# A change to a kernel

A Trainium2 kernel in Tile for eight cores. Each change is traced through the code before it is run; then its result is given, and at the end why.

## The inputs

From the reference program:

~~~python
kernel_name = 'mk_metaformer_d1_conv_nchw512_42a2f5'
~~~

The reference program's inputs, by name, type and shape, before any split over the cores:

~~~text
x: bfloat16 [16, 512, 32, 32]
L0_conv_w_qkv: bfloat16 [1536, 512]
L0_conv_w_proj: bfloat16 [512, 512]
L0_conv_b_proj: bfloat16 [512]
L0_ffn_fc1_w: bfloat16 [2048, 512]
L0_ffn_fc1_b: bfloat16 [2048]
L0_ffn_fc2_w: bfloat16 [256, 2048]
L0_ffn_fc2_b: bfloat16 [256]
~~~

## The kernel

This version passes the check below. Lines that stand in the diff are not repeated here, as marked.

~~~python
# ... lines 1 to 3 stand in the diff
from concourse.libnrt import ArmIdentity, get_dma_mask_from_physical
from concourse.masks import make_identity
F32 = mybir.dt.float32
BF = mybir.dt.bfloat16
AF = mybir.ActivationFunctionType
OP = mybir.AluOpType
AX = mybir.AxisListType
ENG = mybir.EngineType
CORES = ("core_a", "core_b", "hbm")
C = 512
N = 1024
NCH = 2
CT = N // NCH
CF = CT // 2
def input_shard_spec():
    return {
        "x": (CORES, None, None, None),
        "L0_conv_w_proj": (CORES, None),
        "L0_ffn_fc1_w": (CORES, None),
        "L0_ffn_fc2_w": (None, CORES),
    }
def _interp_tables():
    pos = np.linspace(0.0, 1.0, C, dtype=np.float32) * np.float32(C // 2 - 1)
    i0 = np.clip(np.floor(pos).astype(np.int32), 0, C // 2 - 2)
    w = (pos - i0).astype(np.float32)
    wa = w.copy()
    wb = (1.0 - w).astype(np.float32)
    wa[0], wb[0] = 1.0, 0.0
    wa[C - 1], wb[C - 1] = 0.0, 1.0
    return np.broadcast_to(np.stack([wa, wb])[None], (128, 2, C)).copy()
def kernel(tc, ins, outs):
    nc = tc.nc
    out = outs[0].rearrange("b (p k) h w -> b p k (h w)", k=4)
    xin = ins["x"].rearrange("b (p k) h w -> b p k (h w)", k=4)
# ... lines 38 to 88 stand in the diff
                nc.vector.tensor_scalar(wn[:, t], wn[:, t], rm[:], None, OP.subtract)
            pt = pa.tile([128, 4, 2, 128], BF, name="a")
            for j in range(2):
                for k in range(4):
                    nc.tensor.transpose(pt[:, k, j], wn[:, 2 * g + j, k::4], ident[:])
            dst = wT[:, :, 256 * g:256 * g + 256]
            src = pt[:].rearrange("p k j d -> p k (j d)")
            if g % 2 == 0:
# ... lines 97 to 137 stand in the diff
        def w2T(h, m):
            o = 512 + ((h % 2) * 2 + m) * 128
# ... lines 140 to 296 stand in the diff
~~~

## The check

Each version is built for the chip and then run in the instruction-level simulator with its race detector on. The run must end, and the outputs must be finite and agree with the reference within bounds. A version can fail by a data race, a semaphore race, a deadlock, NaN or inf, wrong values, a read of memory that it has not written, or a refusal by the build. The simulator fills memory that was never written with NaN and refuses most reads of bytes that still belong to an earlier tile. Tile gives a tile its slot at its first write; tiles of one tag take their slots in the order in which the code first writes them, while other ready work may be reordered; a deadlock over slots is found when the kernel is built.

## Change 1, to the kernel above

~~~diff
--- before.py
+++ after.py
@@ -1,3 +1,4 @@
+from contextlib import ExitStack
 import numpy as np
 import concourse.bass as bass
 from concourse import mybir
@@ -38,51 +39,56 @@
     groups = [list(range(8))]
     phys = {ArmIdentity(i, n=128).logical: ArmIdentity(i, n=128).pa for i in range(128)}
     tabs = nc.inline_tensor(_interp_tables(), name="interp_tab")
-    stage = nc.dram_tensor("stage", [7 * 2 * NCH, 128, 4 * CT], BF)
+    stage = nc.dram_tensor("stage", [7 * NCH, 128, 4 * CT], BF)
     with (
         tc.sbuf_pool(name="const", bufs=1) as cp,
         tc.sbuf_pool(name="big", bufs=1) as bp,
         tc.sbuf_pool(name="work", bufs=2) as wp,
-        tc.psum_pool(name="pa", bufs=3) as pa,
-        tc.psum_pool(name="pk", bufs=1) as pk,
-        tc.psum_pool(name="psm", bufs=1) as psm,
+        tc.psum_pool(name="pa", bufs=4) as pa,
+        tc.psum_pool(name="pk", bufs=2) as pk,
     ):
-        wn = cp.tile([128, 12, C], BF, name="wn")
+        bstack = ExitStack()
+        sp = bstack.enter_context(tc.sbuf_pool(name="startup", bufs=1))
+        wn = sp.tile([128, 12, C], BF, name="wn")
         wq = ins["L0_conv_w_qkv"].rearrange("(t p) c -> p t c", p=128)
         xt = [bp.tile([128, 4, N], BF, name=f"xt{b}") for b in range(2)]
         nc.sync.dma_start(out=wn[:, 0:4], in_=wq[:, 0:4])
-        nc.scalar.dma_start(out=xt[0][:], in_=xin[0])
+        nc.scalar.dma_start(out=xt[0][:, :, 0:512], in_=xin[0][:, :, 0:512])
         nc.sync.dma_start(out=wn[:, 8:12], in_=wq[:, 8:12])
+        nc.scalar.dma_start(out=xt[0][:, :, 512:1024], in_=xin[0][:, :, 512:1024])
         nc.sync.dma_start(out=wn[:, 4:8], in_=wq[:, 4:8])
-        f1n = cp.tile([128, 2, C], BF, name="f1n")
+        f1n = sp.tile([128, 2, C], BF, name="f1n")
         nc.sync.dma_start(out=f1n[:], in_=ins["L0_ffn_fc1_w"].rearrange("(t p) c -> p t c", p=128))
-        f2n = cp.tile([128, 2, 256], BF, name="f2n")
+        tab = sp.tile([128, 2, C], F32, name="tab")
+        nc.sync.dma_start(out=tab[:], in_=tabs[:])
+        f2n = sp.tile([128, 2, 256], BF, name="f2n")
         nc.sync.dma_start(out=f2n[:], in_=ins["L0_ffn_fc2_w"].rearrange("(p m) h -> p m h", m=2))
-        pjn = cp.tile([64, C], BF, name="pjn")
+        pjn = sp.tile([64, C], BF, name="pjn")
         nc.sync.dma_start(out=pjn[:], in_=ins["L0_conv_w_proj"][:, :])
-        tab = cp.tile([128, 2, C], F32, name="tab")
-        nc.sync.dma_start(out=tab[:], in_=tabs[:])
         bpj = cp.tile([128, 4], BF, name="bpj")
         nc.sync.dma_start(out=bpj[:], in_=ins["L0_conv_b_proj"].rearrange("(p k) -> p k", k=4))
         b1n = cp.tile([16, 128], BF, name="b1n")
         nc.sync.dma_start(out=b1n[:], in_=ins["L0_ffn_fc1_b"].rearrange("(m p) -> m p", p=128))
         b2n = cp.tile([128, 2], BF, name="b2n")
         nc.sync.dma_start(out=b2n[:], in_=ins["L0_ffn_fc2_b"].rearrange("(p m) -> p m", m=2))
-        nc.scalar.dma_start(out=xt[1][:], in_=xin[1])
+        nc.sync.dma_start(out=xt[1][:], in_=xin[1])
         ident = cp.tile([128, 128], BF, name="ident")
         make_identity(nc, ident[:])
         ones = cp.tile([128, 128], BF, name="ones")
         nc.gpsimd.memset(ones[:], 1.0)
         mhalf = cp.tile([128, 8], F32, name="mhalf")
         nc.gpsimd.memset(mhalf[:], -0.5)
+        bd = [cp.tile([128, 4, 128], BF, name=f"bd{b}") for b in range(2)]
+        for b in range(2):
+            nc.gpsimd.memset(bd[b][:], 0.0)
         wT = cp.tile([128, 4, 3 * C], BF, name="wT")
         rs = cp.tile([128, 12], F32, name="rs")
-        for g in (0, 1, 4, 5, 2, 3):
+        def wprep(g):
             for t in (2 * g, 2 * g + 1):
                 if t % 2 == 0:
                     nc.vector.tensor_reduce(rs[:, t:t + 1], wn[:, t], AX.X, OP.add)
                 else:
-                    junk = wp.tile([128, C], BF, name="junk")
+                    junk = sp.tile([128, C], BF, name="junk", bufs=2)
                     nc.scalar.activation(junk[:], wn[:, t], AF.Copy, accum_out=rs[:, t:t + 1])
                 rm = wp.tile([128, 1], F32, name="rm")
                 nc.vector.tensor_scalar(rm[:], rs[:, t:t + 1], 1.0 / C, None, OP.mult)
@@ -97,41 +103,60 @@
                 nc.vector.tensor_copy(dst, src)
             else:
                 nc.scalar.copy(dst, src)
-        mine = cp.tile([128, 1280], BF, name="mine")
+        mine = sp.tile([128, 1280], BF, name="mine")
         every = cp.tile([128, 8, 1280], BF, name="every")
-        fA = cp.tile([128, 2, C + 2], F32, name="fA")
-        fB = cp.tile([128, 2, C + 2], F32, name="fB")
-        w1 = cp.tile([128, 2, 256], F32, name="w1")
-        w1b = cp.tile([128, 2, 256], BF, name="w1b")
-        nc.gpsimd.memset(fA[:, :, 0:1], 0.0)
-        nc.gpsimd.memset(fB[:, :, C:C + 1], 0.0)
-        for t in range(2):
-            nc.gpsimd.tensor_tensor(fA[:, t, 1:C + 1], f1n[:, t], tab[:, 0], OP.mult)
-            nc.gpsimd.tensor_tensor(fB[:, t, 0:C], f1n[:, t], tab[:, 1], OP.mult)
-        nc.gpsimd.tensor_tensor(w1[:], fA[:, :, 0:C:2], fA[:, :, 1:C:2], OP.add)
-        nc.gpsimd.tensor_tensor(w1[:], w1[:], fB[:, :, 1:C:2], OP.add)
-        nc.gpsimd.tensor_tensor(w1[:], w1[:], fB[:, :, 2:C + 2:2], OP.add)
-        f1s = cp.tile([128, 2], F32, name="f1s")
-        nc.vector.tensor_reduce(f1s[:], w1[:], AX.X, OP.add)
-        f1m = cp.tile([128, 2], F32, name="f1m")
-        nc.vector.tensor_scalar(f1m[:], f1s[:], 1.0 / 256, None, OP.mult)
-        for t in range(2):
-            nc.vector.tensor_scalar(w1b[:, t], w1[:, t], f1m[:, t:t + 1], 0.5, OP.subtract, OP.mult)
-        pw = pa.tile([128, 1024], BF, name="a")
-        for t in range(2):
-            for j in range(2):
-                o = (t * 2 + j) * 128
-                nc.tensor.transpose(pw[:, o:o + 128], w1b[:, t, j::2], ident[:])
-                nc.tensor.transpose(pw[:, 512 + o:512 + o + 128], f2n[:, j, 128 * t:128 * t + 128], ident[:])
-        nc.vector.tensor_copy(mine[:, 0:512], pw[:, 0:512])
-        nc.vector.tensor_scalar(mine[:, 512:1024], pw[:, 512:1024], 0.5, None, OP.mult)
-        pw2 = pa.tile([128, 4, 64], BF, name="a")
-        for k in range(4):
-            nc.tensor.transpose(pw2[:, k], pjn[:, 128 * k:128 * k + 128], ident[0:64, 0:64])
-        nc.vector.tensor_copy(mine[:, 1024:1280], pw2[:].rearrange("p k o -> p (k o)"))
-        with tc.collective(replica_groups=groups, shared_outs=[every[:]], sems=1) as cc:
-            inc = cc.remote_dma_broadcast_einops(every[:], mine[:], remote_sem=cc.sems[0], repeat="R p f -> S p R f")
-            cc.wait_inc(cc.sems[0], inc, acquire=[every[:]])
+        pm = cp.tile([128, 128], BF, name="pm")
+        qid = cp.tile([128, 128], BF, name="qid")
+        b1 = cp.tile([128, 16], F32, name="b1")
+        b2 = cp.tile([128, 2], F32, name="b2")
+        bp32 = cp.tile([128, 4], F32, name="bp32")
+        def shared_prep():
+            fA = sp.tile([128, 2, C + 2], F32, name="fA")
+            fB = sp.tile([128, 2, C + 2], F32, name="fB")
+            w1 = sp.tile([128, 2, 256], F32, name="w1")
+            w1b = sp.tile([128, 2, 256], BF, name="w1b")
+            nc.gpsimd.memset(fA[:, :, 0:1], 0.0)
+            nc.gpsimd.memset(fB[:, :, C:C + 1], 0.0)
+            for t in range(2):
+                nc.gpsimd.tensor_tensor(fA[:, t, 1:C + 1], f1n[:, t], tab[:, 0], OP.mult)
+                nc.gpsimd.tensor_tensor(fB[:, t, 0:C], f1n[:, t], tab[:, 1], OP.mult)
+            nc.gpsimd.tensor_tensor(w1[:], fA[:, :, 0:C:2], fA[:, :, 1:C:2], OP.add)
+            nc.gpsimd.tensor_tensor(w1[:], w1[:], fB[:, :, 1:C:2], OP.add)
+            nc.gpsimd.tensor_tensor(w1[:], w1[:], fB[:, :, 2:C + 2:2], OP.add)
+            f1s = sp.tile([128, 2], F32, name="f1s")
+            nc.vector.tensor_reduce(f1s[:], w1[:], AX.X, OP.add)
+            f1m = sp.tile([128, 2], F32, name="f1m")
+            nc.vector.tensor_scalar(f1m[:], f1s[:], 1.0 / 256, None, OP.mult)
+            for t in range(2):
+                nc.vector.tensor_scalar(w1b[:, t], w1[:, t], f1m[:, t:t + 1], 0.5, OP.subtract, OP.mult)
+            return w1b
+        def shared_gather(w1b):
+            pw = pa.tile([128, 1024], BF, name="a")
+            for t in range(2):
+                for j in range(2):
+                    o = (t * 2 + j) * 128
+                    nc.tensor.transpose(pw[:, o:o + 128], w1b[:, t, j::2], ident[:])
+                    nc.tensor.transpose(pw[:, 512 + o:512 + o + 128], f2n[:, j, 128 * t:128 * t + 128], ident[:])
+            nc.vector.tensor_copy(mine[:, 0:512], pw[:, 0:512])
+            nc.vector.tensor_scalar(mine[:, 512:1024], pw[:, 512:1024], 0.5, None, OP.mult)
+            pw2 = pa.tile([128, 4, 64], BF, name="a")
+            for k in range(4):
+                nc.tensor.transpose(pw2[:, k], pjn[:, 128 * k:128 * k + 128], ident[0:64, 0:64])
+            nc.vector.tensor_copy(mine[:, 1024:1280], pw2[:].rearrange("p k o -> p (k o)"))
+            with tc.collective(replica_groups=groups, shared_outs=[every[:]], sems=1) as cc:
+                inc = cc.remote_dma_broadcast_einops(every[:], mine[:], remote_sem=cc.sems[0], repeat="R p f -> S p R f")
+                cc.wait_inc(cc.sems[0], inc, acquire=[every[:]])
+            pb = pa.tile([128, 16], BF, name="a")
+            nc.tensor.transpose(pb[:], b1n[:], ident[0:16, 0:16])
+            nc.vector.tensor_copy(b1[:], pb[:])
+            nc.vector.tensor_scalar(b2[:], b2n[:], 0.5, None, OP.mult)
+            nc.vector.tensor_copy(bp32[:], bpj[:])
+            iv = ident[:].rearrange("p (f t) -> p f t", t=2)
+            pv = pm[:].rearrange("p (f t) -> p f t", t=2)
+            nc.vector.tensor_tensor(pv[:, :, 0:1], iv[:, :, 0:1], iv[:, :, 1:2], OP.subtract)
+            nc.vector.tensor_tensor(pv[:, :, 1:2], iv[:, :, 1:2], iv[:, :, 0:1], OP.subtract)
+            nc.vector.tensor_scalar(pm[:], pm[:], 0.5, None, OP.mult)
+            nc.vector.tensor_scalar(qid[:], ident[:], -0.25, None, OP.mult)
         def w1T(h, j):
             o = ((h % 2) * 2 + j) * 128
             return every[:, h // 2, o:o + 128]
@@ -140,157 +165,304 @@
             return every[:, h // 2, o:o + 128]
         def pjT(pair):
             return every[:, :, 1024 + 64 * pair:1024 + 64 * pair + 64]
-        pb = psm.tile([128, 16], BF, name="sm")
-        nc.tensor.transpose(pb[:], b1n[:], ident[0:16, 0:16])
-        b1 = cp.tile([128, 16], F32, name="b1")
-        nc.vector.tensor_copy(b1[:], pb[:])
-        b2 = cp.tile([128, 2], F32, name="b2")
-        nc.vector.tensor_scalar(b2[:], b2n[:], 0.5, None, OP.mult)
-        bp32 = cp.tile([128, 4], F32, name="bp32")
-        nc.vector.tensor_copy(bp32[:], bpj[:])
-        def ln_stats(src, nt, eps, tagp):
-            sq = wp.tile([128, 4, nt * 128], BF, name=f"sq{tagp}", bufs=1)
-            for k in range(4):
-                nc.scalar.activation(sq[:, k], src[:, k], AF.Square)
-            st = psm.tile([128, 2, nt], F32, name="sm")
-            for i, s in enumerate((src, sq)):
-                for t in range(nt):
-                    for k in range(4):
-                        nc.tensor.matmul(st[:, i, t:t + 1], lhsT=s[:, k, 128 * t:128 * t + 128],
-                                         rhs=ones[:, 0:1], start=k == 0, stop=k == 3)
-            mv = wp.tile([128, 2, nt], F32, name=f"mv{tagp}")
+        def rsqrt_small(st, eps, tag):
+            mv = wp.tile([128, 2, 4], F32, name=f"mv{tag}")
             nc.vector.tensor_scalar(mv[:], st[:], 1.0 / C, None, OP.mult)
-            var = wp.tile([128, nt], F32, name=f"var{tagp}")
+            var = wp.tile([128, 4], F32, name=f"var{tag}")
             nc.vector.tensor_tensor(var[:], mv[:, 0], mv[:, 0], OP.mult)
             nc.vector.tensor_tensor(var[:], mv[:, 1], var[:], OP.subtract)
             nc.vector.tensor_scalar(var[:], var[:], 0.0, eps, OP.max, OP.add)
-            r = wp.tile([128, nt], F32, name=f"r{tagp}")
-            nc.gpsimd.tensor_tensor(r[:], var[:], mhalf[:, 0:nt], OP.pow)
+            r = wp.tile([128, 4], F32, name=f"r{tag}", bufs=4)
+            nc.gpsimd.tensor_tensor(r[:], var[:], mhalf[:, 0:4], OP.pow)
             return r, mv
-        def bcast(vec, nt, tagp):
-            pbt = pa.tile([128, nt * 128], F32, name="a")
-            for t in range(nt):
-                dg = wp.tile([128, 128], BF, name="dg", bufs=4)
-                nc.vector.tensor_scalar(dg[:], ident[:], vec[:, t:t + 1], None, OP.mult)
-                nc.tensor.matmul(pbt[:, 128 * t:128 * t + 128], lhsT=ones[:], rhs=dg[:], start=True, stop=True)
-            sb = wp.tile([128, nt * 128], BF, name=f"bc{tagp}")
-            nc.scalar.copy(sb[:], pbt[:])
-            return sb
-        with tc.collective(replica_groups=groups, shared_outs=[stage[:]], sems=2 * NCH) as cs:
-            for b in range(2):
-                x = xt[b]
-                r1, _ = ln_stats(x, 8, 1e-6, "a")
-                rb = [bcast(r1[:, 4 * i:4 * i + 4], 4, "r1") for i in range(2)]
-                xr = bp.tile([128, 4, N], BF, name="xr")
-                for i in range(2):
-                    s = slice(512 * i, 512 * i + 512)
-                    nc.vector.tensor_tensor(xr[:, :, s], x[:, :, s], rb[i][:].unsqueeze(1).to_broadcast([128, 4, 512]), OP.mult)
-                qe = bp.tile([128, 8, 512], BF, name="qe")
-                vs = bp.tile([128, 8, 512], BF, name="vs")
+        r1 = {}
+        xrt = {}
+        def ln1(b, i):
+            s = slice(512 * i, 512 * i + 512)
+            sq = wp.tile([128, 4, 512], BF, name="sq", bufs=2)
+            if b == 0:
+                nc.scalar.activation(sq[:, 0:2], xt[b][:, 0:2, s], AF.Square)
+                nc.vector.tensor_tensor(sq[:, 2:4], xt[b][:, 2:4, s], xt[b][:, 2:4, s], OP.mult)
+            else:
+                nc.scalar.activation(sq[:], xt[b][:, :, s], AF.Square)
+            st = pa.tile([128, 2, 4], F32, name="a")
+            for t in range(4):
+                for k in range(4):
+                    nc.tensor.matmul(st[:, 0, t:t + 1], lhsT=xt[b][:, k, 512 * i + 128 * t:512 * i + 128 * t + 128],
+                                     rhs=ones[:, 0:1], start=k == 0, stop=k == 3)
+            for t in range(4):
+                for k in range(4):
+                    nc.tensor.matmul(st[:, 1, t:t + 1], lhsT=sq[:, k, 128 * t:128 * t + 128],
+                                     rhs=ones[:, 0:1], start=k == 0, stop=k == 3)
+            r1[b, i], _ = rsqrt_small(st, 1e-6, "a")
+        def rb1(b, i):
+            r = r1[b, i]
+            rh = wp.tile([128, 4], BF, name="rh")
+            nc.vector.tensor_copy(rh[:], r[:])
+            rl = wp.tile([128, 4], F32, name="rl")
+            nc.vector.tensor_tensor(rl[:], r[:], rh[:], OP.subtract)
+            pbt = pa.tile([128, 512], F32, name="a")
+            for t in range(4):
+                dg = wp.tile([128, 2, 128], BF, name="dg", bufs=4)
+                nc.vector.tensor_scalar(dg[:, 0], ident[:], r[:, t:t + 1], None, OP.mult)
+                nc.vector.tensor_scalar(dg[:, 1], ident[:], rl[:, t:t + 1], None, OP.mult)
+                nc.tensor.matmul(pbt[:, 128 * t:128 * t + 128], lhsT=ones[:], rhs=dg[:, 0], start=True, stop=False)
+                nc.tensor.matmul(pbt[:, 128 * t:128 * t + 128], lhsT=ones[:], rhs=dg[:, 1], start=False, stop=True)
+            if i == 0:
+                xrt[b] = bp.tile([128, 4, N], BF, name="xr")
+            s = slice(512 * i, 512 * i + 512)
+            if b == 0:
+                for k in (0, 2):
+                    nc.vector.tensor_tensor(xrt[b][:, k:k + 2, s], xt[b][:, k:k + 2, s], pbt[:].unsqueeze(1).to_broadcast([128, 2, 512]), OP.mult)
+            else:
+                rbs = wp.tile([128, 512], F32, name="rbs")
+                nc.scalar.copy(rbs[:], pbt[:])
+                for k in range(4):
+                    nc.gpsimd.tensor_tensor(xrt[b][:, k, s], xt[b][:, k, s], rbs[:], OP.mult)
+        qe, vs, ke, ks, qsd, vtd, we = {}, {}, {}, {}, {}, {}, {}
+        def T(b, t):
+            x = xt[b]
+            if t == 0:
+                qe[b] = bp.tile([128, 8, 512], BF, name="qe")
+                vs[b] = bp.tile([128, 8, 512], BF, name="vs")
+            xs = [x[:, k, 128 * t:128 * t + 128] for k in range(4)]
+            qp = pa.tile([128, 8, 64], F32, name="a")
+            for k in range(4):
+                nc.tensor.matmul(qp[:].rearrange("p h c -> p (h c)"), lhsT=xs[k], rhs=wT[:, k, 0:512], start=k == 0, stop=k == 3)
+            vp = pa.tile([128, 512], F32, name="a")
+            for k in range(4):
+                nc.tensor.matmul(vp[:], lhsT=xs[k], rhs=wT[:, k, 1024:1536], start=k == 0, stop=k == 3)
+            mx = wp.tile([128, 8], F32, name="mx")
+            nc.vector.tensor_reduce(mx[:], qp[:], AX.X, OP.max)
+            qs = wp.tile([128, 8, 64], F32, name="qs", bufs=5)
+            nc.vector.tensor_tensor(qs[:], qp[:], mx[:].unsqueeze(2).to_broadcast([128, 8, 64]), OP.subtract)
+            vt = wp.tile([128, 512], BF, name="vt", bufs=5)
+            nc.scalar.activation(vt[:], vp[:], AF.Copy, scale=r1[b, t // 4][:, t % 4:t % 4 + 1])
+            qsd[b, t], vtd[b, t] = qs, vt
+        def E(b, t):
+            nc.scalar.activation(qe[b][:, t], qsd[b, t][:].rearrange("p h c -> p (h c)"), AF.Exp, scale=r1[b, t // 4][:, t % 4:t % 4 + 1])
+            sm = wp.tile([128, 8], F32, name="sm_")
+            nc.vector.tensor_reduce(sm[:], qe[b][:, t].rearrange("p (h c) -> p h c", h=8), AX.X, OP.add)
+            nc.vector.reciprocal(sm[:], sm[:])
+            nc.gpsimd.tensor_tensor(vs[b][:, t].rearrange("p (h c) -> p h c", h=8), vtd[b, t][:].rearrange("p (h c) -> p h c", h=8),
+                                    sm[:].unsqueeze(2).to_broadcast([128, 8, 64]), OP.mult)
+        def K(b, m):
+            if m == 0:
+                ke[b] = bp.tile([128, 4, N], BF, name="ke", bufs=2)
+                ks[b] = wp.tile([128, 4], F32, name="ks")
+            kp = pk.tile([128, N], F32, name="k")
+            for i in range(2):
+                for k in range(4):
+                    nc.tensor.matmul(kp[:, 512 * i:512 * i + 512], lhsT=wT[:, k, 512 + 128 * m:640 + 128 * m],
+                                     rhs=xrt[b][:, k, 512 * i:512 * i + 512], start=k == 0, stop=k == 3)
+            km = wp.tile([128, 1], F32, name="km")
+            nc.vector.tensor_reduce(km[:], kp[:], AX.X, OP.max, negate=True)
+            nc.scalar.activation(ke[b][:, m], kp[:], AF.Exp, bias=km[:], accum_out=ks[b][:, m:m + 1])
+        def QV(b):
+            qv = pa.tile([128, 4, 128], F32, name="a")
+            for m in range(4):
                 for t in range(8):
-                    xs = [x[:, k, 128 * t:128 * t + 128] for k in range(4)]
-                    qp = pa.tile([128, 8, 64], F32, name="a")
-                    for k in range(4):
-                        nc.tensor.matmul(qp[:].rearrange("p h c -> p (h c)"), lhsT=xs[k], rhs=wT[:, k, 0:512], start=k == 0, stop=k == 3)
-                    vp = pa.tile([128, 8, 64], F32, name="a")
-                    for k in range(4):
-                        nc.tensor.matmul(vp[:].rearrange("p h c -> p (h c)"), lhsT=xs[k], rhs=wT[:, k, 1024:1536], start=k == 0, stop=k == 3)
-                    mx = wp.tile([128, 8], F32, name="mx")
-                    nc.vector.tensor_reduce(mx[:], qp[:], AX.X, OP.max)
-                    qs = wp.tile([128, 8, 64], F32, name="qs")
-                    nc.vector.tensor_tensor(qs[:], qp[:], mx[:].unsqueeze(2).to_broadcast([128, 8, 64]), OP.subtract)
-                    nc.scalar.activation(qe[:, t], qs[:].rearrange("p h c -> p (h c)"), AF.Exp, scale=r1[:, t:t + 1])
-                    sm = wp.tile([128, 8], F32, name="sm_")
-                    nc.vector.tensor_reduce(sm[:], qe[:, t].rearrange("p (h c) -> p h c", h=8), AX.X, OP.add)
-                    nc.vector.reciprocal(sm[:], sm[:])
-                    nc.vector.tensor_scalar(sm[:], sm[:], r1[:, t:t + 1], None, OP.mult)
-                    nc.vector.tensor_tensor(vs[:, t].rearrange("p (h c) -> p h c", h=8), vp[:], sm[:].unsqueeze(2).to_broadcast([128, 8, 64]), OP.mult)
-                ke = bp.tile([128, 4, N], BF, name="ke")
-                ks = wp.tile([128, 4], F32, name="ks")
+                    nc.tensor.matmul(qv[:, m], lhsT=qe[b][:, t, 128 * m:128 * m + 128], rhs=vs[b][:, t, 128 * m:128 * m + 128],
+                                     start=t == 0, stop=t == 7)
+            nc.vector.tensor_copy(bd[b][0:64, :, 0:64], qv[0:64, :, 0:64])
+            nc.vector.tensor_copy(bd[b][64:128, :, 64:128], qv[64:128, :, 64:128])
+        def WE(b):
+            rk = wp.tile([128, 4], F32, name="rk")
+            nc.vector.reciprocal(rk[:], ks[b][:])
+            we[b] = wp.tile([128, 4, 4, 128], BF, name="we")
+            for m in range(4):
+                wep = pa.tile([128, 8, 64], F32, name="a")
+                nc.tensor.matmul(wep[:], lhsT=bd[b][:, m], rhs=pjT(m), start=True, stop=True)
+                src = wep[:].rearrange("d r o -> d (r o)").rearrange("d (p m) -> d m p", m=4)
+                if m % 2:
+                    nc.scalar.activation(we[b][:, m], src, AF.Copy, scale=rk[:, m:m + 1])
+                else:
+                    nc.vector.tensor_scalar(we[b][:, m], src, rk[:, m:m + 1], None, OP.mult)
+        s2d, sqd, r2d, mrd, lld, based, ecd = {}, {}, {}, {}, {}, {}, {}
+        def Y(b, ch):
+            n0 = ch * CT
+            tt = xt[b][:, :, n0:n0 + CT]
+            sq = wp.tile([128, 4, CT], BF, name="sq", bufs=2)
+            for mt in range(4):
+                yp = pa.tile([128, CT], F32, name="a")
                 for m in range(4):
-                    kp = pk.tile([128, N], F32, name="k")
-                    for i in range(2):
-                        for k in range(4):
-                            nc.tensor.matmul(kp[:, 512 * i:512 * i + 512], lhsT=wT[:, k, 512 + 128 * m:640 + 128 * m],
-                                             rhs=xr[:, k, 512 * i:512 * i + 512], start=k == 0, stop=k == 3)
-                    km = wp.tile([128, 1], F32, name="km")
-                    nc.vector.tensor_reduce(km[:], kp[:], AX.X, OP.max, negate=True)
-                    nc.scalar.activation(ke[:, m], kp[:], AF.Exp, bias=km[:], accum_out=ks[:, m:m + 1])
-                rk = wp.tile([128, 4], F32, name="rk")
-                nc.vector.reciprocal(rk[:], ks[:])
-                qv = pa.tile([128, 4, 128], F32, name="a")
-                for m in range(4):
-                    for t in range(8):
-                        nc.tensor.matmul(qv[:, m], lhsT=qe[:, t, 128 * m:128 * m + 128], rhs=vs[:, t, 128 * m:128 * m + 128],
-                                         start=t == 0, stop=t == 7)
-                bd = wp.tile([128, 4, 128], BF, name="bd")
-                nc.gpsimd.memset(bd[:], 0.0)
-                nc.vector.tensor_copy(bd[0:64, :, 0:64], qv[0:64, :, 0:64])
-                nc.vector.tensor_copy(bd[64:128, :, 64:128], qv[64:128, :, 64:128])
-                we = wp.tile([128, 4, 4, 128], BF, name="we")
-                for m in range(4):
-                    wep = pa.tile([128, 8, 64], F32, name="a")
-                    nc.tensor.matmul(wep[:], lhsT=bd[:, m], rhs=pjT(m), start=True, stop=True)
-                    nc.scalar.activation(we[:, m], wep[:].rearrange("d r o -> d (r o)").rearrange("d (p m) -> d m p", m=4), AF.Copy, scale=rk[:, m:m + 1])
-                for ch in range(NCH):
-                    n0 = ch * CT
-                    tt = bp.tile([128, 4, CT], BF, name="tt", bufs=2)
-                    for mt in range(4):
-                        yp = pa.tile([128, CT], F32, name="a")
-                        for m in range(4):
-                            nc.tensor.matmul(yp[:], lhsT=we[:, m, mt], rhs=ke[:, m, n0:n0 + CT], start=m == 0, stop=m == 3)
-                        nc.vector.scalar_tensor_tensor(tt[:, mt], yp[:], bp32[:, mt:mt + 1], x[:, mt, n0:n0 + CT], OP.add, OP.add)
-                    r2, mv2 = ln_stats(tt, 4, 1e-5, "b")
-                    mr = wp.tile([128, 4], F32, name="mr")
-                    nc.vector.tensor_tensor(mr[:], mv2[:, 0], r2[:], OP.mult)
-                    r2b = bcast(r2, 4, "r2")
-                    mrb = bcast(mr, 4, "mr")
-                    u = wp.tile([128, 4, CT], BF, name="u", bufs=1)
-                    nc.vector.tensor_tensor(u[:], tt[:], r2b[:].unsqueeze(1).to_broadcast([128, 4, CT]), OP.mult)
-                    s2 = wp.tile([128, 2, CT], BF, name="s2", bufs=1)
-                    nc.vector.tensor_tensor(s2[:], u[:, 0::2], u[:, 1::2], OP.add)
-                    ll = wp.tile([128, 2, CF], BF, name="ll")
-                    nc.vector.tensor_tensor(ll[:], s2[:, :, 0::2], s2[:, :, 1::2], OP.add)
-                    nc.gpsimd.tensor_tensor(tt[:], tt[:], u[:], OP.add)
-                    ms = wp.tile([128, CF], F32, name="ms")
-                    nc.vector.tensor_tensor(ms[:], mrb[:, 0::2], mrb[:, 1::2], OP.add)
-                    dd = wp.tile([128, 2, CF], F32, name="dd")
-                    for j in range(2):
-                        nc.vector.scalar_tensor_tensor(dd[:, j], ll[:, j], -0.5, ms[:], OP.mult, OP.add)
-                        nc.vector.tensor_scalar(dd[:, j], dd[:, j], 0.5, b2[:, j:j + 1], OP.mult, OP.add)
-                    ht = wp.tile([128, 16, CF], BF, name="ht", bufs=1)
-                    fo = pk.tile([128, 2, 512], F32, name="fo")
-                    for h in range(16):
-                        hp = pa.tile([128, CF], F32, name="a")
-                        for j in range(2):
-                            nc.tensor.matmul(hp[:], lhsT=w1T(h, j), rhs=ll[:, j], start=j == 0, stop=j == 1)
-                        nc.scalar.activation(ht[:, h], hp[:], AF.Gelu, bias=b1[:, h:h + 1])
-                        for m in range(2):
-                            nc.tensor.matmul(fo[:, m, 0:CF], lhsT=w2T(h, m), rhs=ht[:, h], start=h == 0, stop=h == 15)
-                    ec = wp.tile([128, 2, CF], BF, name="ec", bufs=1)
-                    e = wp.tile([128, 2, CF, 2], BF, name="e", bufs=1)
-                    res = wp.tile([128, 4, CT], BF, name="res")
-                    nc.vector.tensor_tensor(ec[:], fo[:, :, 0:CF], dd[:], OP.add)
-                    for j in range(2):
-                        nc.vector.tensor_tensor(e[:, j], ec[:, j].unsqueeze(2).to_broadcast([128, CF, 2]),
-                                                mrb[:].rearrange("p (f t) -> p f t", t=2), OP.subtract)
-                        nc.vector.tensor_tensor(res[:, 2 * j:2 * j + 2], tt[:, 2 * j:2 * j + 2],
-                                                e[:, j].rearrange("p f t -> p (f t)").unsqueeze(1).to_broadcast([128, 2, CT]), OP.add)
-                    q = b * NCH + ch
-                    nc_out = [out[2 * r + b, :, :, n0:n0 + CT] for r in range(8)]
-                    for arm in tc.SwitchCoreId([ENG.Pool, ENG.SP], n=128):
-                        rank = arm.logical % 8
-                        dst = phys[arm.logical - rank]
-                        if rank:
-                            cs.remote_dma(stage[(rank - 1) * 2 * NCH + q], res[:].rearrange("p k n -> p (k n)"), remote_sem=cs.sems[q],
-                                          pid=dst.pnc, routing_id=dst.rid,
-                                          dma_engine_mask=get_dma_mask_from_physical(arm.pa.phys, dst.phys))
-                        else:
-                            nc.sync.dma_start(out=nc_out[0], in_=res[:])
-                            if q == 0:
-                                cs.wait_entry_barrier(synchronizes=[stage[:]])
-                            tot = sum(bin(get_dma_mask_from_physical(phys[arm.logical + k].phys, dst.phys)).count("1") for k in range(1, 8))
-                            sl = [stage[(k - 1) * 2 * NCH + q] for k in range(1, 8)]
-                            cs.wait_inc(cs.sems[q], tot, acquire=sl)
-                            for k in range(1, 8):
-                                nc.sync.dma_start(out=nc_out[k], in_=sl[k - 1].rearrange("p (k n) -> p k n", k=4))
+                    nc.tensor.matmul(yp[:], lhsT=we[b][:, m, mt], rhs=ke[b][:, m, n0:n0 + CT], start=m == 0, stop=m == 3)
+                nc.vector.scalar_tensor_tensor(tt[:, mt], yp[:], bp32[:, mt:mt + 1], tt[:, mt], OP.add, OP.add)
+                nc.scalar.activation(sq[:, mt], tt[:, mt], AF.Square)
+            s2 = wp.tile([128, 2, CT], BF, name="s2")
+            nc.vector.tensor_tensor(s2[:], tt[:, 0::2], tt[:, 1::2], OP.add)
+            s2d[b, ch], sqd[b, ch] = s2, sq
+        def S(b, ch):
+            s2, sq = s2d[b, ch], sqd[b, ch]
+            st = pa.tile([128, 2, 4], F32, name="a")
+            for t in range(4):
+                for k in range(2):
+                    nc.tensor.matmul(st[:, 0, t:t + 1], lhsT=s2[:, k, 128 * t:128 * t + 128], rhs=ones[:, 0:1], start=k == 0, stop=k == 1)
+            for t in range(4):
+                for k in range(4):
+                    nc.tensor.matmul(st[:, 1, t:t + 1], lhsT=sq[:, k, 128 * t:128 * t + 128], rhs=ones[:, 0:1], start=k == 0, stop=k == 3)
+            r2, mv2 = rsqrt_small(st, 1e-5, "b")
+            mr = wp.tile([128, 4], F32, name="mr")
+            nc.vector.tensor_tensor(mr[:], mv2[:, 0], r2[:], OP.mult)
+            r2d[b, ch] = (r2, mr)
+        def B(b, ch):
+            n0 = ch * CT
+            tt = xt[b][:, :, n0:n0 + CT]
+            r2, mr = r2d[b, ch]
+            s2 = s2d[b, ch]
+            rp = pa.tile([128, CT], F32, name="a")
+            for t in range(4):
+                dg = wp.tile([128, 128], BF, name="dh", bufs=4)
+                nc.vector.tensor_scalar(dg[:], ident[:], r2[:, t:t + 1], None, OP.mult)
+                nc.tensor.matmul(rp[:, 128 * t:128 * t + 128], lhsT=ones[:], rhs=dg[:], start=True, stop=True)
+            nc.vector.tensor_tensor(s2[:], s2[:], rp[:].unsqueeze(1).to_broadcast([128, 2, CT]), OP.mult)
+            ll = wp.tile([128, 2, CF], BF, name="ll")
+            nc.vector.tensor_tensor(ll[:], s2[:, :, 0::2], s2[:, :, 1::2], OP.add)
+            r1b = wp.tile([128, CT], BF, name="r1b")
+            nc.scalar.activation(r1b[:], rp[:], AF.Copy, bias=1.0)
+            mp = pa.tile([128, CT], F32, name="a")
+            for t in range(4):
+                dg = wp.tile([128, 128], BF, name="dh", bufs=4)
+                nc.vector.tensor_scalar(dg[:], pm[:], mr[:, t:t + 1], None, OP.mult)
+                nc.tensor.matmul(mp[:, 128 * t:128 * t + 128], lhsT=ones[:], rhs=dg[:], start=True, stop=True)
+            md = wp.tile([128, CT], BF, name="md")
+            nc.scalar.copy(md[:], mp[:])
+            base = wp.tile([128, 4, CT], BF, name="base")
+            for k in range(4):
+                nc.gpsimd.tensor_tensor(base[:, k], tt[:, k], r1b[:], OP.mult)
+            lld[b, ch], mrd[b, ch], based[b, ch] = ll, md, base
+        def F(b, ch, fill={}):
+            ll = lld[b, ch]
+            ht = wp.tile([128, 16, CF], BF, name="ht", bufs=1)
+            fo = pk.tile([128, 2, 512], F32, name="k")
+            def fc2(h):
+                for m in range(2):
+                    nc.tensor.matmul(fo[:, m, 0:CF], lhsT=w2T(h, m), rhs=ht[:, h], start=False, stop=h == 15)
+            for m in range(2):
+                nc.tensor.matmul(fo[:, m, 0:CF], lhsT=qid[:], rhs=ll[:, m], start=True, stop=False)
+            for h in range(16):
+                hp = pa.tile([128, CF], F32, name="a")
+                for j in range(2):
+                    nc.tensor.matmul(hp[:], lhsT=w1T(h, j), rhs=ll[:, j], start=j == 0, stop=j == 1)
+                nc.scalar.activation(ht[:, h], hp[:], AF.Gelu, bias=b1[:, h:h + 1])
+                if h >= 2:
+                    fc2(h - 2)
+                for f in fill.get(h, ()):
+                    f()
+            fc2(14)
+            fc2(15)
+            ecd[b, ch] = fo
+        def R(b, ch):
+            fo, md, base = ecd[b, ch], mrd[b, ch], based[b, ch]
+            e = wp.tile([128, 2, CT], BF, name="e")
+            for j in range(2):
+                nc.scalar.activation(e[:, j].rearrange("p (f t) -> p f t", t=2), fo[:, j, 0:CF].unsqueeze(2).to_broadcast([128, CF, 2]),
+                                     AF.Identity, bias=b2[:, j:j + 1])
+                nc.vector.tensor_tensor(e[:, j], e[:, j], md[:], OP.subtract)
+                nc.vector.tensor_tensor(base[:, 2 * j:2 * j + 2], base[:, 2 * j:2 * j + 2], e[:, j].unsqueeze(1).to_broadcast([128, 2, CT]), OP.add)
+        entered = []
+        def D(b, ch):
+            n0 = ch * CT
+            q = b * NCH + ch
+            res = based[b, ch]
+            for arm in tc.SwitchCoreId([ENG.Pool, ENG.SP], n=128):
+                rank = arm.logical % 8
+                dst = phys[arm.logical - rank]
+                if rank:
+                    land = stage[(rank - 1) * NCH + ch] if b == 0 else stg[:, ch, rank - 1]
+                    cs.remote_dma(land, res[:].rearrange("p k n -> p (k n)"), remote_sem=cs.sems[q],
+                                  pid=dst.pnc, routing_id=dst.rid,
+                                  dma_engine_mask=get_dma_mask_from_physical(arm.pa.phys, dst.phys))
+                else:
+                    nc.sync.dma_start(out=out[b, :, :, n0:n0 + CT], in_=res[:])
+                    if not entered:
+                        cs.wait_entry_barrier(synchronizes=[stage[:], stg[:]])
+                        entered.append(1)
+                    tot = sum(bin(get_dma_mask_from_physical(phys[arm.logical + k].phys, dst.phys)).count("1") for k in range(1, 8))
+                    if b == 0:
+                        sl = [stage[(k - 1) * NCH + ch] for k in range(1, 8)]
+                    else:
+                        sl = [stg[:, ch, k - 1] for k in range(1, 8)]
+                    cs.wait_inc(cs.sems[q], tot, acquire=sl)
+                    for k in range(1, 8):
+                        nc.sync.dma_start(out=out[2 * k + b, :, :, n0:n0 + CT], in_=sl[k - 1].rearrange("p (k n) -> p k n", k=4))
+        stg = cp.tile([128, NCH, 7, 4 * CT], BF, name="stg")
+        wprep(0)
+        wprep(1)
+        ln1(0, 0)
+        wprep(4)
+        wprep(5)
+        ln1(0, 1)
+        w1b = shared_prep()
+        with tc.manual_schedule(engines={ENG.PE, ENG.Activation}):
+            T(0, 0)
+            T(0, 1)
+            E(0, 0)
+            rb1(0, 0)
+            wprep(2)
+            wprep(3)
+            T(0, 2)
+            E(0, 1)
+            rb1(0, 1)
+            shared_gather(w1b)
+            bstack.close()
+            T(0, 3)
+            E(0, 2)
+            K(0, 0)
+            T(0, 4)
+            E(0, 3)
+            ln1(1, 0)
+            T(0, 5)
+            E(0, 4)
+            K(0, 1)
+            ln1(1, 1)
+            T(0, 6)
+            E(0, 5)
+            T(0, 7)
+            E(0, 6)
+            K(0, 2)
+            E(0, 7)
+            K(0, 3)
+            QV(0)
+            T(1, 0)
+            WE(0)
+            T(1, 1)
+            E(1, 0)
+            Y(0, 0)
+            E(1, 1)
+            rb1(1, 0)
+            S(0, 0)
+            Y(0, 1)
+            rb1(1, 1)
+            T(1, 2)
+            B(0, 0)
+            S(0, 1)
+            T(1, 3)
+            E(1, 2)
+            E(1, 3)
+            with tc.collective(replica_groups=groups, shared_outs=[stage[:], stg[:]], sems=2 * NCH) as cs:
+                F(0, 0, {3: [lambda: T(1, 4)], 6: [lambda: B(0, 1)], 9: [lambda: T(1, 5)], 13: [lambda: T(1, 6)]})
+                T(1, 7)
+                R(0, 0)
+                D(0, 0)
+                E(1, 4)
+                K(1, 0)
+                E(1, 5)
+                K(1, 1)
+                E(1, 6)
+                K(1, 2)
+                E(1, 7)
+                K(1, 3)
+                QV(1)
+                F(0, 1, {4: [lambda: WE(1)], 10: [lambda: Y(1, 0)], 15: [lambda: S(1, 0)]})
+                R(0, 1)
+                D(0, 1)
+                Y(1, 1)
+                B(1, 0)
+                S(1, 1)
+                F(1, 0, {8: [lambda: B(1, 1)]})
+                R(1, 0)
+                D(1, 0)
+                F(1, 1)
+                R(1, 1)
+                D(1, 1)
~~~

### Trace

1. The hunks, in order.
 - `ExitStack` is imported.
 - `stage` shrinks from 28 to 14 rows.
 - PSUM becomes `pa` bufs=4 and `pk` bufs=2; `psm` is gone.
 - The load-time tiles move to a pool `startup` (`sp`).
 - The loads of `xt[0]` are split in two, and `xt[1]` moves to the sync queue.
 - `bd` becomes two constant tiles.
 - Weight prep and the gather become functions.
 - `pm` and `qid` are new.
 - The body is cut into `ln1`, `rb1`, `T`, `E`, `K`, `QV`, `WE`, `Y`, `S`, `B`, `F`, `R`, `D`, issued, except for `ln1(0, 0)` and `ln1(0, 1)`, under `manual_schedule` for PE and Activation.
 - `stg` is a new SBUF landing tile [128, 2, 7, 2048] in `const`.

2. PSUM. `pa` tiles are at most 2 KiB (`[128, 512]` F32, or `[128, 4, 2, 128]` BF), so there are 4 banks. `kp` `[128, 1024]` F32 and `fo` `[128, 2, 512]` F32 share tag `k` at 2 banks each, times 2, so 4 banks. The total is 8 of 8, which fits.

3. Does any accumulation group get cleared? In `F`, `fo[:, m]` is one bank per m. The `qid` matmul has `start=True`, and all `fc2` matmuls use `start=False` on the same columns. The two m live in different banks, so neither clears the other. In `rb1` each 128-column group runs start then stop before the next start; clearing the bits leaves finished data, as the Trainium skill states on its PSUM page.

4. Could `pk` slots deadlock? `K(0,3)` is consumed by its own reduce and Exp. `fo(0,0)` takes a slot and is freed by `R(0,0)`, issued before `K(1,0)`. `fo(0,1)` is freed by `R(0,1)` before `F(1,0)`. No cycle is found.

5. Work slots.
 - `qs` and `vt` have 5 buffers. The greatest lag is `T(1,4)` to `T(1,7)` before `E(1,4)`, which is four.
 - `ra` has 4 buffers for four `r1` tiles.
 - `base` has 2: `B(1,0)` follows `D(0,0)`, and `B(1,1)` at h=8 of `F(1,0)` follows `D(0,1)`.
 - `s2` and `sq`: `Y(1,0)` comes after `B(0,0)` and `S(0,0)`, and `Y(1,1)` comes after `B(0,1)` and `S(0,1)`.
 - `xr`: the first write for b=1 is in `rb1(1,0)`, after `K(0,3)`. `qe` and `vs` for b=1 are first written in `E(1,0)`, after `QV(0)`.
 Each wait points backwards in the code.

6. In-place `tt` on `xt[b]`. `Y(0,0)` overwrites `xt[0]` columns 0 to 511 after `T(0,7)` and `rb1(0,1)`. `Y(1,0)` sits at h=10 of `F(0,1)`, after `T(1,7)`. Every reader of the old x is earlier in the code, so Tile's tracking orders them.

7. Arithmetic. The old residual was `-0.25*ll + 0.5*(me+mo) + b2 + fo - m_t`. For even t that leaves `-0.5*(me-mo)`; `pm` even columns give `0.5*(me-mo)` and `md` is subtracted. Odd columns mirror this. `qid` supplies -0.25·ll and `b2` enters as the Identity bias. `tt + u` becomes `tt*(1+r2)` through `bias=1.0`. `vt` carries r1 and `sm` the reciprocal sum, with the same product as before. The values agree.

8. The landing index. For b=0, `(rank - 1) * NCH + ch` reaches 6·2+1 = 13 of 14 rows. For b=1, `stg[:, ch, rank - 1]` reaches [1, 6]. Both are in range, and the readers use the same expressions.

9. The entry barrier. The old `if q == 0` ran for every rank-0 arm. The new `if not entered` is Python state shared by the arms, so only the first rank-0 arm traced holds `wait_entry_barrier`. On eight cores with logical ids 0 to 7 the executed rank-0 arm would be that first one. Arms for 8, 16 and so on lose it; whether the builder objects is not shown by the printed lines. This stays a lesser doubt.

10. Operands. GpSimd reads only SBUF: `rbs`, `vt`, `sm`, `tt`, `r1b`. VectorE instructions take one PSUM tensor at most (`s2` with `rp`, `xt` with `pbt`, `yp` with `tt`). The ScalarE read of `fo` with a broadcast last dimension stays in one partition. All are legal.

11. SBUF space, since `stg` is large. Bytes per partition, small tiles rounded to 32.
 `const`:
 - `stg` 2·7·2048·2 = 57344, `every` 20480, `wT` 12288, `bd` 2048.
 - Five 256-byte tiles (`b1n`, `ident`, `ones`, `pm`, `qid`) 1280.
 - The rest (`bpj`, `b2n`, `mhalf`, `rs`, `b1`, `b2`, `bp32`) 288.
 - Sum 93728.
 `big`:
 - `xt` 16384, `xr` 8192, `qe` 8192, `vs` 8192, `ke` 2·8192 = 16384.
 - Sum 57344.

12. `work`:
 - `sq` 8192, `dg` 2048, `rbs` 4096, `qs` 10240, `vt` 5120, `we` 8192, `s2` 4096.
 - `dh` 1024, `ll` 2048, `r1b` 2048, `md` 2048, `base` 8192, `ht` 8192, `e` 4096.
 - That is 69632; the small statistics tags add 1088.
 - Sum 70720.
 The three pools that live to the end total 93728 + 57344 + 70720 = 221792.

13. The limit. The Trainium skill's SBUF page gives 224 KiB active and about 208 KiB usable after the 16 KiB descriptor scratch, that is 212992. The sum exceeds it by 8800 bytes, even with `startup` fully returned by `bstack.close()`. Does reuse rescue it? `startup` adds `wn` 12288, `tab` 4096, `fA` and `fB` about 8200, and more, near 36 KiB, but its space is already counted as zero here. `const`, `big` and `work` stay open to the end, and every tag in them is written. Only freeing a tag's slots before its pool closes, or a scratch smaller than stated, would make room, and no printed line shows either.

14. The old sum for comparison: about 68 KB of constants, 57 KB of `big` and 70 KB of `work`, about 195 KB, under 212992. The passing version therefore does not contradict the limit. The growth comes mainly from `stg`.

15. Weighing. Slot order, PSUM, arithmetic and operands close. The barrier in one arm is a possible fault only. The space total is met first, at the build, and is over by 8800 bytes on the stated figure. The forecast is that the build refuses the kernel for lack of SBUF space; the main doubt is how the allocator reuses slots and how much scratch it reserves.

Verdict before the run: the build refuses it (chance of passing: 36 in 100).

### Result

The version was refused by the build.

~~~text
ValueError: Not enough space for pool "work" with 69.0625 kb per partition, max_allocated=0 in MemoryType.SB. There was 60.3125 kb per partition left
Pool allocated at kernel.py:55
~~~

## Trying a fix

Step 13 found it: `work` needs 69.0625 kb (70720 bytes), but 60.3125 remain, 8960 bytes short. `startup`, 36480 bytes, opens inside these pools, so it likely adds to them. `stg` must follow `bstack.close()`; `ke` and `we` need one buffer each, since their b=1 writes follow the b=0 readers.

~~~diff
--- before.py
+++ after.py
@@ -249,5 +249,5 @@
         def K(b, m):
             if m == 0:
-                ke[b] = bp.tile([128, 4, N], BF, name="ke", bufs=2)
+                ke[b] = bp.tile([128, 4, N], BF, name="ke")
                 ks[b] = wp.tile([128, 4], F32, name="ks")
             kp = pk.tile([128, N], F32, name="k")
@@ -270,5 +270,5 @@
             rk = wp.tile([128, 4], F32, name="rk")
             nc.vector.reciprocal(rk[:], ks[b][:])
-            we[b] = wp.tile([128, 4, 4, 128], BF, name="we")
+            we[b] = wp.tile([128, 4, 4, 128], BF, name="we", bufs=1)
             for m in range(4):
                 wep = pa.tile([128, 8, 64], F32, name="a")
@@ -387,5 +387,4 @@
                     for k in range(1, 8):
                         nc.sync.dma_start(out=out[2 * k + b, :, :, n0:n0 + CT], in_=sl[k - 1].rearrange("p (k n) -> p k n", k=4))
-        stg = cp.tile([128, NCH, 7, 4 * CT], BF, name="stg")
         wprep(0)
         wprep(1)
@@ -441,4 +440,6 @@
             E(1, 2)
             E(1, 3)
+            lp = bstack.enter_context(tc.sbuf_pool(name="landing", bufs=1))
+            stg = lp.tile([128, NCH, 7, 4 * CT], BF, name="stg")
             with tc.collective(replica_groups=groups, shared_outs=[stage[:], stg[:]], sems=2 * NCH) as cs:
                 F(0, 0, {3: [lambda: T(1, 4)], 6: [lambda: B(0, 1)], 9: [lambda: T(1, 5)], 13: [lambda: T(1, 6)]})
@@ -467,2 +468,3 @@
                 R(1, 1)
                 D(1, 1)
+            bstack.close()
~~~

The message implies a limit of 212832 bytes. `const`, `big` and `work` fall to 152160; `startup` makes 188640, and later `stg` makes 209504, so both fit. `K(1, 0)` follows `Y(0, 1)`, and so does `WE(1)`, so single buffers wait only on earlier work. Risks are the reused space under a remote landing tile, a pool opened under `manual_schedule`, and the barrier held in one arm, none of which has run yet. Chance of passing: 66 in 100.

The patched version was refused by the build.

~~~text
ValueError: After the barrier signal I-1146 (kernel.py:444), a core can reach the end of the program without waiting for the barrier (by arm 10 of any switch_core_id). On that path, issue one of the tc.collective's transfers or signals, or call its wait_entry_barrier.
~~~

### A second try, on top of the first

The first try's cause held: no pool is refused now, and a second fault that the space error hid shows. The message says that after barrier signal I-1146 a core taking arm 10 can reach the end without waiting for the barrier. In `D`, arms with a nonzero `rank` issue `cs.remote_dma`, which counts. A `rank` 0 arm issues no transfer, so it needs `cs.wait_entry_barrier`. The change guards that call with `if not entered`, but `entered` is one Python list shared by all 128 arms. The first rank-0 arm traced appends to it, and the other 15 build without the call. Arm 10 is likely numbered otherwise than `arm.logical`, and is one of those 15. Each rank-0 arm needs the call once, in the first `D`. The test `q == 0` gives that, as in the passing version; `entered` then has no use.

~~~diff
--- before.py
+++ after.py
@@ -361,5 +361,4 @@
                 nc.vector.tensor_tensor(e[:, j], e[:, j], md[:], OP.subtract)
                 nc.vector.tensor_tensor(base[:, 2 * j:2 * j + 2], base[:, 2 * j:2 * j + 2], e[:, j].unsqueeze(1).to_broadcast([128, 2, CT]), OP.add)
-        entered = []
         def D(b, ch):
             n0 = ch * CT
@@ -376,7 +375,6 @@
                 else:
                     nc.sync.dma_start(out=out[b, :, :, n0:n0 + CT], in_=res[:])
-                    if not entered:
+                    if q == 0:
                         cs.wait_entry_barrier(synchronizes=[stage[:], stg[:]])
-                        entered.append(1)
                     tot = sum(bin(get_dma_mask_from_physical(phys[arm.logical + k].phys, dst.phys)).count("1") for k in range(1, 8))
                     if b == 0:
~~~

`D(0, 0)` is the first `D` and the only one with `q == 0`, so all 16 rank-0 arms hold the wait once, before any `wait_inc`, and every other arm issues a transfer. The space total stays at 209504 bytes. What remains is whatever the build had not reached: the reuse of `startup` bytes by `stg`, slot order under `manual_schedule`, and the numeric bounds. The form of the guard passed before, which weighs for it. Chance of passing: 72 in 100.

The patched version passed the check.

The runs confirm the space repair and then the barrier repair, though the patched version was not run on a chip. It cures both faults. No run tested the move of `stg` or either smaller buffer count alone, so the need for each rests on the sums. `ke` and `we` give up their second buffers. By the same sums, reducing `qs` to four buffers beside the `ke` cut would leave `we` at two; no run tested that.

## Why change 1 failed

The rule that a pool must fit what the pools before it left comes from the message. The landing tile used up that room: it adds 57344 bytes to `const`, more than the tiles moved to `startup` give back. `big` stays at 57344 bytes, since the second `ke` buffer takes what the two `tt` buffers gave up, and `work`, with five `qs` buffers, needs only about 200 bytes more than before. The earlier kernel had two `we` buffers as well, but it landed all the results in DRAM, with one `ke` and a two-buffer `qs`, at about 196000 bytes.

The second fault has its own rule, also from a message: once a collective's barrier is signalled, a core must not be able to reach the end of the program by any arm of a switch over cores without waiting for it, either through a transfer or signal of that collective or through its `wait_entry_barrier`. The build judges all arms of the switch, not only those that eight cores execute. The earlier `if q == 0:` was evaluated alike for each arm, and this protected the rank-0 arms.

On a chip. The build refuses this version, so no program exists and nothing reaches a chip.

The trace in hindsight. The forecast was right. Step 13 decided it, on the sums of steps 11 and 12. Its shortfall of 8800 bytes is 160 less than the message gives, a gap that the printed lines do not explain. The refusal also settles step 13's doubt: neither slots freed early nor a scratch smaller than stated made room here.

Step 9 saw the barrier missing from the later rank-0 arms but kept it as a lesser doubt, because eight cores would execute the first one. The first refusal hid this fault. Once space was made, the builder objected to it, and the patched version passed with the wait back in every rank-0 arm.

To carry over. When a change moves a landing buffer from DRAM into an SBUF pool opened at the start and deepens other tags, add up every pool open together in bytes, tags times buffers, against the usable partition space, and check which pools are closed before the large tile is opened. Where a switch over cores is built arm by arm, also check that no Python state shared by the arms drops a barrier wait from the later ones.
